# A change to a kernel

A Trainium2 kernel in raw Bass. Each change is traced through the code before it is run; then its result is given, and at the end why.

## The inputs

From the reference program:

~~~python
kernel_name = 'mk_gnn_resnorm_d1_gnn_r8_6d634c'
_drawn_inputs = setup_inputs
def setup_inputs(seed: int=0):
    np.random.seed(seed)
    _w = jnp.asarray
    def _rec_inputs():
        import jax
        import jax.numpy as jnp
        _gk = jax.random.key(seed)
        x = -0.000202 + 1 * jax.random.normal(jax.random.fold_in(_gk, 1), (12500, 64), jnp.float32)
        src = jax.random.randint(jax.random.fold_in(_gk, 2), (400000,), 0, 12500, jnp.int32)
        dst = jnp.minimum((12500 * jax.random.uniform(jax.random.fold_in(_gk, 3), (400000,)) ** 2.0).astype(jnp.int32), 99999)
        _o = jnp.argsort(dst, stable=True)
        src = src[_o]
        dst = dst[_o]
        edge_attr_64 = -8.47137e-05 + 0.99988 * jax.random.normal(jax.random.fold_in(_gk, 11), (400000, 64), jnp.float32)
        return (x, src, dst, edge_attr_64)
    x, src, dst, edge_attr_64 = _rec_inputs()
    def _L0_gnn_setup():
        import jax, jax.numpy as jnp
        import numpy as np
        D = 64
        N_ATOMS = 12500
        N_BONDS = 187500
        def _gated_mlp(x, W1, b1, W2, b2, G1, g1, G2, g2):
            h = jax.nn.silu(x @ W1 + b1)
            h = jax.nn.silu(h @ W2 + b2)
            g = jax.nn.silu(x @ G1 + g1)
            g = jax.nn.sigmoid(g @ G2 + g2)
            return h * g
        key = jax.random.key(seed)
        ks = jax.random.split(key, 8)
        s = 1.0 / np.sqrt(D)
        return {'atom_features': jax.random.normal(ks[0], (N_ATOMS, D), jnp.float32), 'bond_features': jax.random.normal(ks[1], (N_BONDS, D), jnp.float32), 'W1': jax.random.normal(ks[2], (D, D), jnp.float32) * s, 'b1': jnp.zeros((D,), jnp.float32), 'W2': jax.random.normal(ks[3], (D, D), jnp.float32) * s, 'b2': jnp.zeros((D,), jnp.float32), 'G1': jax.random.normal(ks[4], (D, D), jnp.float32) * s, 'g1': jnp.zeros((D,), jnp.float32), 'G2': jax.random.normal(ks[5], (D, D), jnp.float32) * s, 'g2': jnp.zeros((D,), jnp.float32), 'bond_atom_indices': jax.random.randint(ks[6], (N_BONDS, 2), 0, N_ATOMS, jnp.int32)}
    _L0_gnn_all = _L0_gnn_setup()
    _L0_gnn_in = {k: v for k, v in _L0_gnn_all.items() if k in ('W1', 'b1', 'W2', 'b2', 'G1', 'g1', 'G2', 'g2')}
    del _L0_gnn_all
    return {'x': x, 'src': src, 'dst': dst, 'edge_attr_64': edge_attr_64, 'L0_gnn_W1': _L0_gnn_in['W1'], 'L0_gnn_b1': _L0_gnn_in['b1'], 'L0_gnn_W2': _L0_gnn_in['W2'], 'L0_gnn_b2': _L0_gnn_in['b2'], 'L0_gnn_G1': _L0_gnn_in['G1'], 'L0_gnn_g1': _L0_gnn_in['g1'], 'L0_gnn_G2': _L0_gnn_in['G2'], 'L0_gnn_g2': _L0_gnn_in['g2']}
def setup_inputs(seed=0):
    import zlib
    import numpy as np
    out = dict(_drawn_inputs(seed))
    spreads = {'L0_gnn_b1': (0.0, 0.1),
     'L0_gnn_b2': (0.0, 0.1),
     'L0_gnn_g1': (0.0, 0.327),
     'L0_gnn_g2': (0.0, 0.1)}
    factors = {}
    for name, (base, spread) in spreads.items():
        noise = np.random.default_rng([zlib.crc32(name.encode()), seed]).standard_normal(out[name].shape)
        drawn = base * np.exp(spread * noise) if base else spread * noise
        out[name] = jnp.asarray(drawn.astype(out[name].dtype))
    for name, factor in factors.items():
        out[name] = (out[name] * factor).astype(out[name].dtype)
    return out
~~~

## The kernel

This version passes the check below.

~~~python
import numpy as np
import concourse.bass as bass
from concourse import mybir
from contextlib import ExitStack
P = 128
D = 64
NODES = 12500
EDGES = 400000
TILE = 128
TILES = 4
HALF = TILE * TILES
CHUNK = 2 * HALF
BODY = 4
CHUNKS = -(-EDGES // (CHUNK * BODY)) * BODY
HALVES = 2 * CHUNKS
WINDOW = 48
BLOCKS = -(-NODES // P)
NODES_PAD = BLOCKS * P
SUM_COLS = -(-NODES_PAD // WINDOW) * WINDOW
LEAD = 2
SLOTS = 4
ZEROS = SUM_COLS // 3, SUM_COLS * 2 // 3
WINDOWS = SUM_COLS // WINDOW
LAST_BASE = SUM_COLS - WINDOW
FINAL = 7
FINALS = BLOCKS // FINAL
DIRECT = 2
EPS = 1e-5
assert (FINAL + 1) * D <= HALF
assert FINALS * FINAL == BLOCKS and CHUNKS % BODY == 0 and CHUNKS <= HALF
assert BLOCKS == CHUNKS // BODY and FINALS % 2 == 0 and DIRECT == 2
def build(nc, x_nodes, x_edges, dst_firsts, dst_tiles, first_weights, second_weights, b_first, b_second, out):
    fp32, bf16, i32 = mybir.dt.float32, mybir.dt.bfloat16, mybir.dt.int32
    ALU, ACT, AX = mybir.AluOpType, mybir.ActivationFunctionType, mybir.AxisListType
    def exists(c):
        return not isinstance(c, int) or 0 <= c < CHUNKS
    def wait(eng, sem, value):
        if not isinstance(value, int) or value > 0:
            eng.wait_ge(sem, value)
    def pipeline(eng, step):
        for s in range(-LEAD, BODY):
            step(0, s)
        with eng.Fori(1, CHUNKS // BODY - 1) as j:
            for s in range(BODY):
                step(j, s)
        for s in range(BODY + LEAD):
            step(CHUNKS // BODY - 1, s)
    with ExitStack() as ctx:
        def sb(name, shape, dt=fp32):
            return ctx.enter_context(nc.sbuf_tensor(name, shape, dt))
        def ps(name, shape):
            return ctx.enter_context(nc.psum_tensor(name, shape, fp32))
        def sem(name):
            return ctx.enter_context(nc.semaphore(name))
        w1g1 = sb("w1g1", [P, P])
        w2g2 = sb("w2g2", [P, D])
        b1g1 = sb("b1g1", [P, 1])
        bias_in = sb("bias_in", [P, D])
        bias_two = sb("bias_two", [P, 2, D])
        bias_rest = sb("bias_rest", [P, 2, D])
        bias_mid = sb("bias_mid", [P, D], bf16)
        bias_rows = sb("bias_rows", [P, D], bf16)
        bias_ones = sb("bias_ones", [P, D], bf16)
        warm_rows = sb("warm_rows", [P, P], bf16)
        iota = sb("iota", [P, WINDOW])
        fold = sb("fold", [P, D])
        x_in = [sb(f"x_in{s}", [P, HALF]) for s in range(SLOTS)]
        hidden = [sb(f"hidden{s}", [P, 2, HALF]) for s in range(2)]
        silu = [sb(f"silu{s}", [P, 2 * TILES, D]) for s in range(2)]
        gate = [sb(f"gate{s}", [P, 2 * TILES, D]) for s in range(2)]
        msg = [sb(f"msg{s}", [P, 2 * TILES, D]) for s in range(2)]
        onehot = [sb(f"onehot{s}", [P, 2 * TILES, WINDOW]) for s in range(2)]
        dst_t = sb("dst_t", [P, CHUNKS, 2 * TILES], i32)
        dst_first = sb("dst_first", [P, CHUNKS], i32)
        base = sb("base", [P, CHUNKS])
        dst_starts = sb("dst_starts", [1, 2, CHUNKS], i32)
        starts = sb("starts", [1, 2, CHUNKS], i32)
        rel_ends = sb("rel_ends", [P, 2, CHUNKS])
        above = sb("above", [P, CHUNKS])
        outside = sb("outside", [P, HALF], bf16)
        chunk_outside = sb("chunk_outside", [1, CHUNKS], i32)
        most_outside = sb("most_outside", [1, 1], i32)
        rel = sb("rel", [P, CHUNKS, 2 * TILES])
        target = sb("target", [P, 1, 2 * TILES])
        staged = [sb(f"staged{s}", [P, 2, WINDOW]) for s in range(2)]
        sums = sb("sums", [P, SUM_COLS])
        x_t = sb("x_t", [D, P])
        fours = sb("fours", [D, 1])
        y = sb("y", [P, BLOCKS, D])
        sq = [sb(f"sq{s}", [P, FINAL, D]) for s in range(2)]
        stat = sb("stat", [P, 3, BLOCKS])
        eps = sb("eps", [P, 1])
        warm = sb("warm", [1, 1])
        p_first = [ps(f"p_first{s}", [P, 2, HALF]) for s in range(2)]
        p_second = [ps(f"p_second{s}", [P, 2, 2 * TILES, D]) for s in range(2)]
        w1_in, w2_in, b1_in = sem("w1_in"), sem("w2_in"), sem("b1_in")
        x_loaded = [sem(f"x_loaded{s}") for s in range(SLOTS)]
        dst_t_in = sem("dst_t_in")
        firsts_in, starts_in, base_ready, starts_ready = sem("firsts_in"), sem("starts_in"), sem("base_ready"), sem("starts_ready")
        fours_ready, x_t_in, x_scaled, x_added = sem("fours_ready"), sem("x_t_in"), sem("x_scaled"), sem("x_added")
        eps_ready = sem("eps_ready")
        iota_ready, consts = sem("iota_ready"), sem("consts")
        warm_rows_ready, bias_ones_ready, bias_step = sem("warm_rows_ready"), sem("bias_ones_ready"), sem("bias_step")
        first_begun, second_begun, seg_begun = sem("first_begun"), sem("second_begun"), sem("seg_begun")
        sums_zero, sums_third_zero = sem("sums_zero"), sem("sums_third_zero")
        rel_ready, rel_ended = sem("rel_ready"), sem("rel_ended")
        outside_step, outside_counted = sem("outside_step"), sem("outside_counted")
        chunk_outside_ready, most_ready = sem("chunk_outside_ready"), sem("most_ready")
        first_done, hidden_ready = sem("first_done"), sem("hidden_ready")
        second_done, silu_ready, gate_ready = sem("second_done"), sem("silu_ready"), sem("gate_ready")
        onehot_ready, msg_ready = sem("onehot_ready"), sem("msg_ready")
        biased, bias_two_in, bias_in_ready, second_warm = (sem("biased"), sem("bias_two_in"), sem("bias_in_ready"),
                                                           sem("second_warm"))
        w_biased = sem("sweep_biased")
        seg_done, sums_staged, sums_added = sem("seg_done"), sem("sums_staged"), sem("sums_added")
        w_x, w_first = sem("sweep_x"), sem("sweep_first")
        w_hidden, w_second, w_silu, w_gate = sem("sweep_hidden"), sem("sweep_second"), sem("sweep_silu"), sem("sweep_gate")
        w_msg, w_half = sem("sweep_msg"), sem("sweep_half")
        w_target, w_onehot, w_seg, w_added = sem("sweep_target"), sem("sweep_onehot"), sem("sweep_seg"), sem("sweep_added")
        swept = sem("swept")
        fold_done, y_copied = sem("fold_done"), sem("y_copied")
        squared, summed, std_ready, rstd_ready = sem("squared"), sem("summed"), sem("std_ready"), sem("rstd_ready")
        normed, direct_normed = sem("normed"), sem("direct_normed")
        stored = sem("stored")
        def folded(f):
            banks = [p[:, o, :, :].rearrange("p t d -> p (t d)") for p in p_second for o in range(2)]
            banks += [p[:, o, :] for p in p_first for o in range(2)]
            return banks[f % 8][:, 0:FINAL * D]
        def is_direct(f):
            return f % DIRECT == 1
        def directs(f):
            return sum(is_direct(g) for g in range(f + 1))
        def copies(f):
            return f + 1 - directs(f)
        def sweep(eng, chunk_work, sems, before=None, after=None, settle=None, finish=None):
            eng.wait_ge(most_ready, 1)
            most = eng.value_load(most_outside[0:1, 0:1])
            def work():
                if before:
                    before()
                eng.wait_ge(chunk_outside_ready, 1)
                with eng.Fori(0, CHUNKS) as c:
                    wide = eng.value_load(chunk_outside[0:1, bass.ds(c, 1)])
                    with eng.If(wide > 0):
                        chunk_work(c)
                    with eng.Else():
                        settle(c) if settle else eng.drain()
                        for sem, by in sems:
                            eng.sem_inc(sem, by)
                if after:
                    after()
            if finish:
                with eng.If(most < 1):
                    finish()
                with eng.Else():
                    work()
                    finish()
            else:
                with eng.If(most > 0):
                    work()
        def norm(eng, f, source, normed):
            cols = slice(f * FINAL, (f + 1) * FINAL)
            eng.tensor_tensor(y[:, cols, :], source,
                              stat[:, 2, cols].rearrange("p (b o) -> p b o", o=1).broadcast_to([P, FINAL, D]),
                              ALU.mult).then_inc(normed, 1)
        block = ctx.enter_context(nc.Block())
        @block.sync
        def _(sp):
            def load_x(j, s):
                sp.dma_start(x_in[s][:, :], x_edges[:, bass.ds(j * SLOTS + s, 1), :].rearrange("p a n -> p (a n)"))\
                  .then_inc(x_loaded[s], 16)
            def load_dst_t(j):
                part = bass.ds(j * BODY, BODY)
                sp.dma_start(dst_t[:, part, :], dst_tiles[:, part, :]).then_inc(dst_t_in, 16)
            def load_nodes(b):
                sp.dma_start(x_t[:, :], x_nodes[:, bass.ds(b, 1), :].rearrange("d a n -> d (a n)")).then_inc(x_t_in, 16)
            load_x(0, 0)
            load_x(0, 1)
            load_dst_t(0)
            for h in range(2):
                sp.dma_start(dst_first[D * h:D * h + D, :], dst_firsts[h:h + 1].rearrange("o c -> (o c)")
                             .partition_broadcast(D)).then_inc(firsts_in, 16)
            sp.dma_start(dst_starts[:, :, :].rearrange("p h c -> p (h c)"), dst_firsts.rearrange("(o h) c -> o (h c)", o=1))\
              .then_inc(starts_in, 16)
            load_x(0, 2)
            load_x(0, 3)
            for j in range(1, 3):
                for s in range(SLOTS):
                    sp.wait_ge(first_done, (j - 1) * SLOTS + s + 1)
                    load_x(j, s)
                wait(sp, x_added, j - 1)
                load_nodes(j - 1)
                sp.wait_ge(rel_ready, j)
                load_dst_t(j)
            with sp.Fori(3, CHUNKS // SLOTS - 1) as j:
                for s in range(SLOTS):
                    sp.wait_ge(first_done, j * SLOTS + (s + 1 - SLOTS))
                    load_x(j, s)
                sp.wait_ge(x_added, j - 1)
                load_nodes(j - 1)
                sp.wait_ge(rel_ready, j)
                load_dst_t(j)
            for s in range(SLOTS):
                sp.wait_ge(first_done, CHUNKS - 2 * SLOTS + s + 1)
                load_x(CHUNKS // SLOTS - 1, s)
            sp.wait_ge(rel_ready, CHUNKS // BODY - 1)
            load_dst_t(CHUNKS // BODY - 1)
            for b in range(BLOCKS - 2, BLOCKS):
                sp.wait_ge(x_added, b)
                load_nodes(b)
            def chunk_work(c):
                sp.wait_ge(w_added, c * WINDOWS + 1)
                sp.dma_start(x_in[0][:, :], x_edges[:, bass.ds(c, 1), :].rearrange("p a n -> p (a n)"))\
                  .then_inc(w_x, 16)
            def before():
                sp.wait_ge(sums_added, HALVES)
                sp.sem_inc(w_x, 16)
            sweep(sp, chunk_work, [(w_x, 16)], before, settle=lambda c: sp.wait_ge(w_x, c * 16 + 16))
            for f in range(FINALS):
                if is_direct(f):
                    sp.wait_ge(direct_normed, directs(f))
                else:
                    sp.wait_ge(normed, copies(f))
                sp.dma_start(out[:, f * FINAL:(f + 1) * FINAL, :], y[:, f * FINAL:(f + 1) * FINAL, :])\
                  .then_inc(stored, 16)
            sp.wait_ge(stored, 16 * FINALS)
        @block.gpsimd
        def _(pool):
            pool.memset(warm_rows[:, :], 1.0).then_inc(warm_rows_ready, 1)
            pool.memset(bias_ones[:, :], 0.0).then_inc(bias_ones_ready, 1)
            pool.wait_ge(bias_ones_ready, 1)
            for k, rows in enumerate((slice(0, 1), slice(32, 34), slice(D, D + 1), slice(D + 32, D + 34))):
                pool.memset(bias_ones[rows, :], 1.0).then_inc(bias_ones_ready, 1)
                pool.wait_ge(bias_ones_ready, k + 2)
            pool.memset(fours[:, :], 4.0).then_inc(fours_ready, 1)
            pool.memset(eps[:, :], 4 * EPS).then_inc(eps_ready, 1)
            pool.iota(iota[:, :], [[1, WINDOW]], base=0, channel_multiplier=0,
                      allow_small_or_imprecise_dtypes=True).then_inc(iota_ready, 1)
            pool.memset(sums[:, ZEROS[0]:ZEROS[1]], 0.0).then_inc(sums_zero, 1)
            pool.wait_ge(bias_two_in, 16)
            pool.wait_ge(sums_zero, 1)
            for h in range(2):
                rows = slice(D * h, D * h + D)
                pool.tensor_copy(bias_in[rows, :], bias_two[rows, h, :]).then_inc(bias_in_ready, 1)
            pool.wait_ge(bias_in_ready, 2)
            pool.tensor_copy(bias_rows[:, :], bias_in[:, :]).then_inc(bias_step, 1)
            pool.wait_ge(bias_step, 1)
            pool.tensor_tensor(bias_rest[:, 0, :], bias_in[:, :], bias_rows[:, :], ALU.subtract).then_inc(bias_step, 1)
            pool.wait_ge(bias_step, 2)
            pool.tensor_copy(bias_mid[:, :], bias_rest[:, 0, :]).then_inc(bias_step, 1)
            pool.wait_ge(bias_step, 3)
            pool.tensor_tensor(bias_rest[:, 1, :], bias_rest[:, 0, :], bias_mid[:, :], ALU.subtract).then_inc(bias_step, 1)
            pool.wait_ge(bias_step, 4)
            for h in range(2):
                k = D * h + 32
                pool.tensor_copy(bias_rows[k:k + 32, :], bias_rest[k:k + 32, 1, :]).then_inc(bias_step, 1)
                pool.wait_ge(bias_step, 5 + 2 * h)
                pool.tensor_copy(bias_rows[k:k + 1, :], bias_mid[k:k + 1, :]).then_inc(bias_step, 1)
                pool.wait_ge(bias_step, 6 + 2 * h)
            pool.wait_ge(starts_in, 16)
            pool.tensor_scalar(starts[:, :, :], dst_starts[:, :, :], 0.0, float(LAST_BASE), ALU.max, ALU.min)\
                .then_inc(starts_ready, 1)
            pool.memset(sums[:, ZEROS[1]:], 0.0).then_inc(sums_zero, 1)
            def window_starts(c):
                return nc.values_load_multi_w_load_instructions(
                    starts[0:1, :, bass.ds(c, 1)].rearrange("p h o -> p (h o)"), engines=[mybir.EngineType.Pool],
                    min_val=0, max_val=LAST_BASE,
                    skip_runtime_bounds_check_because="bases() clamps every start on the chip")[1]
            def add_nodes(b):
                pool.wait_ge(x_t_in, b * 16 + 16)
                pool.tensor_tensor(x_t[:, :], x_t[:, :], fours[:, :].broadcast_to([D, P]), ALU.mult).then_inc(x_scaled, 1)
                cols = bass.ds(b * P, P)
                pool.wait_ge(x_scaled, b + 1)
                pool.wait_ge(sums_added, b * (2 * BODY) + 4)
                pool.tensor_tensor(sums[0:D, cols], sums[0:D, cols], x_t[:, :], ALU.add).then_inc(x_added, 1)
            def add(b, s):
                c = b * BODY + s
                at = window_starts(c)
                pool.wait_ge(sums_staged, c + 1)
                for h in range(2):
                    if s == 2 and h == 0:
                        pool.wait_ge(x_added, b + 1)
                    wait(pool, sums_added, c * 2 + h)
                    pool.tensor_tensor(sums[:, bass.ds(at[h], WINDOW)], sums[:, bass.ds(at[h], WINDOW)],
                                       staged[s % 2][:, h, :], ALU.add).then_inc(sums_added, 1)
                if s == 1:
                    add_nodes(b)
            pool.wait_ge(sums_zero, 2)
            pool.wait_ge(sums_third_zero, 1)
            pool.wait_ge(fours_ready, 1)
            pool.wait_ge(starts_ready, 1)
            for s in range(BODY):
                add(0, s)
            pool.memset(fold[:, :], -1 / D).then_inc(consts, 1)
            pool.wait_ge(consts, 1)
            for h in range(2):
                pool.affine_select(out=fold[:, :], in_=fold[:, :], compare_op=ALU.not_equal, fill=1 - 1 / D,
                                   base=-D * h, pattern=[[-1, D]], channel_multiplier=1).then_inc(consts, 1)
                pool.wait_ge(consts, 2 + h)
            with pool.Fori(1, CHUNKS // BODY) as j:
                for s in range(BODY):
                    add(j, s)
            for f in range(FINALS):
                if not is_direct(f):
                    pool.wait_ge(rstd_ready, f // 2 + 1)
                    pool.wait_ge(y_copied, copies(f))
                    norm(pool, f, y[:, f * FINAL:(f + 1) * FINAL, :], normed)
        @block.scalar
        def _(act):
            act.dma_start(w1g1[:, :], first_weights).then_inc(w1_in, 16)
            act.dma_start(b1g1[:, :], b_first).then_inc(b1_in, 16)
            act.dma_start(bias_two[:, :, :].rearrange("p k d -> p (k d)"), b_second.rearrange("k d -> (k d)")
                          .partition_broadcast(P)).then_inc(bias_two_in, 16)
            act.wait_ge(warm_rows_ready, 1)
            act.activation(warm[:, :], warm_rows[0:1, 0:1], ACT.Silu)
            act.dma_start(w2g2[:, :], second_weights).then_inc(w2_in, 16)
            def first(s, hidden_ready):
                act.activation(hidden[s % 2][:, :, :], p_first[s % 2][:, :, :], ACT.Silu, bias=b1g1[:, 0:1])\
                   .then_inc(hidden_ready, 1)
            def second(s, silu_ready, gate_ready):
                act.activation(silu[s % 2][:, :, :], p_second[s % 2][:, 0, :, :], ACT.Silu).then_inc(silu_ready, 1)
                act.activation(gate[s % 2][:, :, :], p_second[s % 2][:, 1, :, :], ACT.Tanh, scale=0.5).then_inc(gate_ready, 1)
            def step(j, s):
                c = j * BODY + s
                if exists(c):
                    act.wait_ge(second_done, c + 1)
                    wait(act, msg_ready, c - 1)
                    second(s, silu_ready, gate_ready)
                if exists(c + 2):
                    if isinstance(j, int) and c == -2:
                        act.wait_ge(b1_in, 16)
                    act.wait_ge(first_done, c + 3)
                    first(s + 2, hidden_ready)
            pipeline(act, step)
            def chunk_work(c):
                act.wait_ge(w_first, c + 1)
                first(0, w_hidden)
                act.wait_ge(w_second, c + 1)
                second(0, w_silu, w_gate)
            sweep(act, chunk_work, [(w_hidden, 1), (w_silu, 1), (w_gate, 1)])
            act.activation(warm[:, :], warm_rows[0:1, 0:1], ACT.Sqrt)
            act.wait_ge(eps_ready, 1)
            for f in range(FINALS + 1):
                if f < FINALS:
                    act.wait_ge(fold_done, f + 1)
                    if f >= 2:
                        act.wait_ge(summed, f - 1)
                    act.activation(sq[f % 2][:, :, :].rearrange("p b d -> p (b d)"), folded(f), ACT.Square, scale=0.125)\
                       .then_inc(squared, 1)
                    if not is_direct(f):
                        act.activation(y[:, f * FINAL:(f + 1) * FINAL, :].rearrange("p b d -> p (b d)"), folded(f), ACT.Copy)\
                           .then_inc(y_copied, 1)
                if f and f % 2 == 0:
                    cols = slice((f - 2) * FINAL, f * FINAL)
                    act.wait_ge(summed, f)
                    act.activation(stat[:, 1, cols], stat[:, 0, cols], ACT.Sqrt, bias=eps[:, 0:1]).then_inc(std_ready, 1)
        @block.vector
        def _(dve):
            def hot(s, relative, onehot_ready):
                dve.tensor_tensor(onehot[s % 2][:, :, :],
                                  iota[:, :].rearrange("p (o w) -> p o w", o=1).broadcast_to([P, 2 * TILES, WINDOW]),
                                  relative.rearrange("p h (i o) -> p (h i) o", o=1)
                                  .broadcast_to([P, 2 * TILES, WINDOW]),
                                  ALU.is_equal).then_inc(onehot_ready, 1)
            def message(s, msg_ready):
                dve.scalar_tensor_tensor(msg[s % 2][:, :, :], gate[s % 2][:, :, :], 1.0, silu[s % 2][:, :, :],
                                         ALU.add, ALU.mult).then_inc(msg_ready, 1)
            def preset(biased):
                dve.tensor_copy(p_second[0][:, :, :, :], bias_two[:, :, :].rearrange("p k (o d) -> p k o d", o=1)
                                .broadcast_to([P, 2, 2 * TILES, D])).then_inc(biased, 1)
            def gated(c, s):
                dve.wait_ge(silu_ready, c + 1)
                dve.wait_ge(gate_ready, c + 1)
                message(s, msg_ready)
            def step(j, s):
                c = j * BODY + s
                if isinstance(j, int) and c == -2:
                    dve.memset(sums[:, 0:ZEROS[0]], 0.0).then_inc(sums_third_zero, 1)
                    dve.wait_ge(firsts_in, 32)
                    bases(slice(0, BODY))
                    dve.wait_ge(bias_two_in, 16)
                    dve.wait_ge(second_warm, 1)
                    preset(biased)
                    dve.wait_ge(dst_t_in, 16)
                    dve.wait_ge(base_ready, 1)
                    relative(0)
                    dve.wait_ge(iota_ready, 1)
                if exists(c) and s % 2 == 0:
                    gated(c, s)
                if exists(c - 1):
                    dve.wait_ge(seg_done, c)
                    wait(dve, sums_added, c * 2 - 4)
                    dve.tensor_copy(staged[(s - 1) % 2][:, :, :], p_first[(s - 1) % 2][:, :, 0:WINDOW])\
                       .then_inc(sums_staged, 1)
                if exists(c) and s % 2 == 1:
                    gated(c, s)
                if s % 2 == 0 and exists(c) and exists(c + 2):
                    preset(biased)
                if s == 3 and exists(c + 1):
                    dve.wait_ge(dst_t_in, j * 16 + 32)
                    if isinstance(j, int) and j == 0:
                        dve.wait_ge(base_ready, 2)
                    relative(j + 1)
                if exists(c + 1):
                    if s == 3 or isinstance(j, int) and c == -1:
                        dve.wait_ge(rel_ready, j + 1 + (s + 1) // BODY)
                    hot(s + 1, rel[:, bass.ds(c + 1, 1), :], onehot_ready)
                if exists(c) and s == 0:
                    rel_extremes(j)
                if isinstance(j, int) and c == 1:
                    bases(slice(BODY, CHUNKS))
                if isinstance(j, int) and c == CHUNKS - 3:
                    flag_outside()
                if isinstance(j, int) and c == CHUNKS - 1:
                    most()
            def relative(j):
                chunks = bass.ds(j * BODY, BODY)
                dve.tensor_tensor(rel[:, chunks, :], dst_t[:, chunks, :],
                                  base[:, chunks].rearrange("p (c o) -> p c o", o=1).broadcast_to([P, BODY, 2 * TILES]),
                                  ALU.subtract).then_inc(rel_ready, 1)
            def bases(part):
                dve.tensor_scalar(base[:, part], dst_first[:, part], 0.0, float(LAST_BASE), ALU.max, ALU.min)\
                   .then_inc(base_ready, 1)
            def rel_extremes(j):
                chunks = bass.ds(j * BODY, BODY)
                dve.tensor_reduce(rel_ends[:, 0, chunks], rel[:, chunks, :], AX.X, ALU.max).then_inc(rel_ended, 1)
                dve.tensor_reduce(rel_ends[:, 1, chunks], rel[:, chunks, :], AX.X, ALU.min).then_inc(rel_ended, 1)
            def flag_outside():
                dve.wait_ge(rel_ended, 2 * (CHUNKS // BODY))
                dve.tensor_scalar(above[:, :], rel_ends[:, 0, :], float(WINDOW - 1), None, ALU.is_gt)\
                   .then_inc(outside_step, 1)
                dve.wait_ge(outside_step, 1)
                dve.memset(outside[:, CHUNKS:], 0.0).then_inc(outside_step, 1)
                dve.scalar_tensor_tensor(outside[:, 0:CHUNKS], rel_ends[:, 1, :], 0.0, above[:, :], ALU.is_lt, ALU.add)\
                   .then_inc(outside_step, 1)
            def most():
                dve.wait_ge(outside_counted, 1)
                dve.tensor_copy(chunk_outside[:, :], p_second[0][0:1, 0, :, :].rearrange("p t d -> p (t d)")[:, 0:CHUNKS]).then_inc(chunk_outside_ready, 1)
                dve.tensor_reduce(most_outside[:, :], p_second[0][0:1, 0, :, :].rearrange("p t d -> p (t d)")[:, 0:CHUNKS], AX.X, ALU.max).then_inc(most_ready, 1)
            pipeline(dve, step)
            def chunk_work(c):
                chunk = bass.ds(c, 1)
                dve.wait_ge(w_target, c * (3 + WINDOWS) + 1)
                dve.tensor_scalar(target[:, :, :], rel[:, chunk, :], float(WINDOW), float(1 << 20),
                                  ALU.is_lt, ALU.mult).then_inc(w_target, 1)
                dve.wait_ge(w_target, c * (3 + WINDOWS) + 2)
                dve.scalar_tensor_tensor(target[:, :, :], rel[:, chunk, :], 0.0, target[:, :, :],
                                         ALU.is_ge, ALU.mult).then_inc(w_target, 1)
                dve.wait_ge(w_target, c * (3 + WINDOWS) + 3)
                dve.tensor_tensor(target[:, :, :], target[:, :, :], dst_t[:, chunk, :], ALU.add).then_inc(w_target, 1)
                dve.wait_ge(w_silu, c + 1)
                dve.wait_ge(w_gate, c + 1)
                preset(w_biased)
                message(0, w_msg)
                with dve.Fori(0, WINDOWS) as w:
                    n = c * WINDOWS + w
                    dve.wait_ge(w_target, c * (3 + WINDOWS) + w + 4)
                    hot(0, target[:, :, :], w_onehot)
                    dve.wait_ge(w_onehot, n + 1)
                    dve.tensor_scalar(target[:, :, :], target[:, :, :], float(WINDOW), None, ALU.subtract)\
                       .then_inc(w_target, 1)
                    dve.wait_ge(w_seg, n + 1)
                    window = bass.ds(w * WINDOW, WINDOW)
                    dve.tensor_tensor(sums[:, window], sums[:, window], p_first[1][:, 0, 0:WINDOW], ALU.add)\
                       .then_inc(w_half, 1)
                    dve.wait_ge(w_half, n + 1)
                    dve.tensor_tensor(sums[:, window], sums[:, window], p_first[1][:, 1, 0:WINDOW], ALU.add)\
                       .then_inc(w_added, 1)
            def before():
                dve.wait_ge(sums_added, HALVES)
                preset(w_biased)
                dve.sem_inc(w_added, 1)
                dve.sem_inc(w_target, 1)
            sweep(dve, chunk_work, [(w_target, 3 + WINDOWS), (w_biased, 1), (w_msg, 1), (w_onehot, WINDOWS),
                                    (w_half, WINDOWS), (w_added, WINDOWS)], before,
                  after=lambda: dve.drain().then_inc(swept, 1))
            def variance(f):
                cols = slice(f * FINAL, (f + 1) * FINAL)
                dve.wait_ge(squared, f + 1)
                dve.tensor_reduce(stat[:, 0, cols], sq[f % 2][:, :, :], AX.X, ALU.add).then_inc(summed, 1)
            def inverse(n):
                cols = slice(2 * n * FINAL, (2 * n + 2) * FINAL)
                dve.wait_ge(std_ready, n + 1)
                dve.reciprocal(stat[:, 2, cols], stat[:, 1, cols]).then_inc(rstd_ready, 1)
            def direct(f):
                dve.wait_ge(rstd_ready, f // 2 + 1)
                norm(dve, f, folded(f).rearrange("p (b d) -> p b d", d=D), direct_normed)
            for f in range(FINALS + 1):
                if f < FINALS:
                    variance(f)
                if f and f % 2 == 0:
                    inverse(f // 2 - 1)
                    direct(f - 1)
        @block.tensor
        def _(pe):
            def keep_warm(n):
                for _ in range(n):
                    pe.matmul(p_first[0][:, 0, :], warm_rows[:, :],
                              warm_rows[:, :].rearrange("p (o n) -> p o n", o=1).broadcast_to([P, TILES, P]),
                              start=True, stop=True, skip_group_check=True)
            pe.wait_ge(warm_rows_ready, 1)
            for o in range(2):
                warm = pe.matmul(p_second[0][:, o, :, :].rearrange("p t d -> p (t d)"), warm_rows[:, :],
                                 warm_rows[:, :].rearrange("p (o n) -> p o n", o=1).broadcast_to([P, TILES, P]),
                                 start=True, stop=True, skip_group_check=True)
            warm.then_inc(second_warm, 1)
            keep_warm(6)
            pe.wait_ge(w1_in, 16)
            def first(s, first_done):
                pe.sem_inc(first_begun, 1)
                for h in range(2):
                    rows = slice(D * h, D * h + D)
                    for o in range(2):
                        to = slice(D * o, D * o + D)
                        last = pe.matmul(p_first[s % 2][to, h, :], w1g1[rows, to], x_in[s % SLOTS][rows, :],
                                         start=True, stop=True)
                last.then_inc(first_done, 1)
            def second(s, second_done):
                pe.sem_inc(second_begun, 1)
                for o in range(2 if s % 2 else 0):
                    rows = slice(D * o, D * o + D)
                    for m in range(2):
                        pe.matmul(p_second[s % 2][D * m:D * m + D, o, :, :], bias_ones[rows, :],
                                  bias_rows[rows, :].rearrange("p (o n) -> p o n", o=1).broadcast_to([D, 2 * TILES, D]),
                                  start=True, stop=False, skip_group_check=True)
                for t in range(2 * TILES):
                    edges = slice(t * D, t * D + D)
                    for o in range(2):
                        rows = slice(D * o, D * o + D)
                        for h in range(2):
                            last = pe.matmul(p_second[s % 2][D * h:D * h + D, o, t, :], hidden[s % 2][rows, h, edges],
                                             w2g2[rows, :], start=False, stop=True, skip_group_check=True)
                last.then_inc(second_done, 1)
            def segment(s, p_seg, seg_done):
                pe.sem_inc(seg_begun, 1)
                for t in range(2 * TILES):
                    to = slice(D * (t % 2), D * (t % 2) + D)
                    for h in range(2):
                        edges = slice(D * h, D * h + D)
                        last = pe.matmul(p_seg[to, h, 0:WINDOW], msg[s % 2][edges, t, :], onehot[s % 2][edges, t, :],
                                         start=(t < 2), stop=(t >= 2 * TILES - 2), skip_group_check=True)
                last.then_inc(seg_done, 1)
            def begin():
                for c in range(4):
                    if c > 1:
                        if c == 2:
                            pe.wait_ge(w2_in, 16)
                            pe.wait_ge(biased, 1)
                        if c == 3:
                            pe.wait_ge(bias_ones_ready, 5)
                            pe.wait_ge(bias_step, 8)
                        pe.wait_ge(hidden_ready, c - 1)
                        second(c - 2, second_done)
                    pe.wait_ge(x_loaded[c], 16)
                    first(c, first_done)
            def sums_of(c, s):
                pe.wait_ge(onehot_ready, c + 1)
                pe.wait_ge(msg_ready, c + 1)
                if not isinstance(c, int) or c + 2 < CHUNKS:
                    pe.wait_ge(hidden_ready, c + 3)
                if isinstance(c, int) and c >= CHUNKS - 2:
                    pe.wait_ge(sums_staged, c - 1)
                segment(s, p_first[s % 2], seg_done)
            begin()
            with pe.Fori(0, CHUNKS // BODY - 1) as j:
                for s in range(BODY):
                    c = j * BODY + s
                    sums_of(c, s)
                    if s % 2 == 0:
                        pe.wait_ge(biased, j * (BODY // 2) + (s // 2 + 2))
                    pe.wait_ge(gate_ready, c + 1)
                    second(s + 2, second_done)
                    pe.wait_ge(sums_staged, c + 1)
                    pe.wait_ge(x_loaded[s], j * 16 + 32)
                    first(s + 4, first_done)
            for s in range(BODY):
                c = CHUNKS - BODY + s
                if s == 3:
                    pe.wait_ge(gate_ready, CHUNKS - 1)
                    pe.wait_ge(outside_step, 3)
                    pe.matmul(p_second[0][:, 0, :, :].rearrange("p t d -> p (t d)"), warm_rows[:, :],
                              outside[:, :], start=True, stop=True, skip_group_check=True).then_inc(outside_counted, 1)
                sums_of(c, s)
                if s < 2:
                    if s == 0:
                        pe.wait_ge(biased, CHUNKS // 2)
                    pe.wait_ge(gate_ready, c + 1)
                    second(s + 2, second_done)
            def chunk_work(c):
                pe.wait_ge(w_x, c * 16 + 32)
                first(0, w_first)
                pe.wait_ge(w_hidden, c + 1)
                pe.wait_ge(w_biased, c + 1)
                second(0, w_second)
                with pe.Fori(0, WINDOWS) as w:
                    n = c * WINDOWS + w
                    pe.wait_ge(w_msg, c + 1)
                    pe.wait_ge(w_onehot, n + 1)
                    pe.wait_ge(w_added, n + 1)
                    segment(0, p_first[1], w_seg)
            def finish():
                pe.wait_ge(chunk_outside_ready, 1)
                keep_warm(2)
                pe.wait_ge(consts, 3)
                pe.wait_ge(sums_added, HALVES)
                pe.wait_ge(x_added, BLOCKS)
                for f in range(FINALS):
                    if f >= 8:
                        pe.wait_ge(squared, f - 7)
                        if is_direct(f - 8):
                            pe.wait_ge(direct_normed, directs(f - 8))
                        else:
                            pe.wait_ge(y_copied, copies(f - 8))
                    for b in range(FINAL):
                        n = f * FINAL + b
                        for o in range(2):
                            nodes = slice(n * P + o * D, n * P + (o + 1) * D)
                            last = pe.matmul(folded(f)[o * D:(o + 1) * D, b * D:(b + 1) * D], sums[:, nodes], fold[:, :],
                                             start=True, stop=True, skip_group_check=True)
                    last.then_inc(fold_done, 1)
            sweep(pe, chunk_work, [(w_first, 1), (w_second, 1), (w_seg, WINDOWS)],
                  before=lambda: pe.wait_ge(sums_added, HALVES),
                  after=lambda: pe.wait_ge(swept, 1), finish=finish)
def kernel(x, src, dst, edge_attr_64, L0_gnn_W1, L0_gnn_b1, L0_gnn_W2, L0_gnn_b2,
           L0_gnn_G1, L0_gnn_g1, L0_gnn_G2, L0_gnn_g2):
    import concourse.bacc as bacc
    from concourse.bass_utils import run_bass_kernel_spmd
    f32 = np.float32
    e = np.zeros((CHUNKS * CHUNK, D), f32)
    e[:EDGES] = np.asarray(edge_attr_64)
    d = np.full((CHUNKS * CHUNK,), NODES, np.int32)
    d[:EDGES] = np.asarray(dst)
    n = np.zeros((NODES_PAD, D), f32)
    n[:NODES] = np.asarray(x)
    w1g1 = np.concatenate([np.asarray(L0_gnn_W1), np.asarray(L0_gnn_G1)], 1)
    w2g2 = np.concatenate([np.asarray(L0_gnn_W2), np.asarray(L0_gnn_G2)], 0)
    arrays = {
        "x_nodes": n.T.reshape(D, BLOCKS, P),
        "x_edges": e.reshape(CHUNKS, 2, HALF, D).transpose(1, 3, 0, 2).reshape(P, CHUNKS, HALF),
        "dst_firsts": d.reshape(CHUNKS, 2, HALF)[:, :, 0].T,
        "dst_tiles": d.reshape(CHUNKS, 2, 2 * TILES, D).transpose(1, 3, 0, 2).reshape(P, CHUNKS, 2 * TILES),
        "w_first": np.concatenate([w1g1, w1g1], 0),
        "w_second": w2g2,
        "b_first": np.concatenate([np.asarray(L0_gnn_b1), np.asarray(L0_gnn_g1)]).reshape(P, 1),
        "b_second": np.stack([np.asarray(L0_gnn_b2), np.asarray(L0_gnn_g2)], 0),
    }
    arrays = {k: np.ascontiguousarray(v) for k, v in arrays.items()}
    nc = bacc.Bacc("TRN2", target_bir_lowering=False, num_devices=1)
    args = [nc.dram_tensor(k, v.shape, mybir.dt.from_np(v.dtype), kind="ExternalInput").ap()
            for k, v in arrays.items()]
    out = nc.dram_tensor("out", (P, BLOCKS, D), mybir.dt.float32, kind="ExternalOutput").ap()
    build(nc, *args, out)
    r = run_bass_kernel_spmd(nc, [arrays], core_ids=[0])
    return np.ascontiguousarray(r.results[0]["out"].transpose(1, 0, 2).reshape(NODES_PAD, D)[:NODES])
~~~

## The check

Each version is built for the chip and then run in the instruction-level simulator with its race detector on. The run must end, and the outputs must be finite and agree with the reference within bounds. A version can fail by a data race, a semaphore race, a deadlock, NaN or inf, wrong values, a read of memory that it has not written, or a refusal by the build. The simulator fills memory that was never written with NaN and refuses most reads of bytes that still belong to an earlier tile.

## Change 1, to the kernel above

~~~diff
--- before.py
+++ after.py
@@ -11,6 +11,7 @@
 HALF = TILE * TILES
 CHUNK = 2 * HALF
 BODY = 4
+PRESETS = 3
 CHUNKS = -(-EDGES // (CHUNK * BODY)) * BODY
 HALVES = 2 * CHUNKS
 WINDOW = 48
@@ -326,6 +327,11 @@
                     act.wait_ge(second_done, c + 1)
                     wait(act, msg_ready, c - 1)
                     second(s, silu_ready, gate_ready)
+                if exists(c - 1):
+                    act.wait_ge(seg_done, c)
+                    wait(act, sums_added, c * 2 - 4)
+                    act.activation(staged[(s - 1) % 2][:, :, :], p_first[(s - 1) % 2][:, :, 0:WINDOW], ACT.Copy)\
+                       .then_inc(sums_staged, 1)
                 if exists(c + 2):
                     if isinstance(j, int) and c == -2:
                         act.wait_ge(b1_in, 16)
@@ -365,9 +371,9 @@
             def message(s, msg_ready):
                 dve.scalar_tensor_tensor(msg[s % 2][:, :, :], gate[s % 2][:, :, :], 1.0, silu[s % 2][:, :, :],
                                          ALU.add, ALU.mult).then_inc(msg_ready, 1)
-            def preset(biased):
-                dve.tensor_copy(p_second[0][:, :, :, :], bias_two[:, :, :].rearrange("p k (o d) -> p k o d", o=1)
-                                .broadcast_to([P, 2, 2 * TILES, D])).then_inc(biased, 1)
+            def preset(s, o, biased):
+                dve.tensor_copy(p_second[s % 2][:, o, :, :], bias_two[:, o, :].rearrange("p (k d) -> p k d", k=1)
+                                .broadcast_to([P, 2 * TILES, D])).then_inc(biased, 1)
             def gated(c, s):
                 dve.wait_ge(silu_ready, c + 1)
                 dve.wait_ge(gate_ready, c + 1)
@@ -380,22 +386,21 @@
                     bases(slice(0, BODY))
                     dve.wait_ge(bias_two_in, 16)
                     dve.wait_ge(second_warm, 1)
-                    preset(biased)
+                    for k in range(2):
+                        for o in range(2):
+                            preset(k, o, biased)
                     dve.wait_ge(dst_t_in, 16)
                     dve.wait_ge(base_ready, 1)
                     relative(0)
                     dve.wait_ge(iota_ready, 1)
-                if exists(c) and s % 2 == 0:
+                if exists(c):
+                    presets = (s + 2) % BODY < PRESETS and exists(c + 2)
+                    if presets:
+                        dve.wait_ge(silu_ready, c + 1)
+                        preset(s, 0, biased)
                     gated(c, s)
-                if exists(c - 1):
-                    dve.wait_ge(seg_done, c)
-                    wait(dve, sums_added, c * 2 - 4)
-                    dve.tensor_copy(staged[(s - 1) % 2][:, :, :], p_first[(s - 1) % 2][:, :, 0:WINDOW])\
-                       .then_inc(sums_staged, 1)
-                if exists(c) and s % 2 == 1:
-                    gated(c, s)
-                if s % 2 == 0 and exists(c) and exists(c + 2):
-                    preset(biased)
+                    if presets:
+                        preset(s, 1, biased)
                 if s == 3 and exists(c + 1):
                     dve.wait_ge(dst_t_in, j * 16 + 32)
                     if isinstance(j, int) and j == 0:
@@ -404,6 +409,7 @@
                 if exists(c + 1):
                     if s == 3 or isinstance(j, int) and c == -1:
                         dve.wait_ge(rel_ready, j + 1 + (s + 1) // BODY)
+                    wait(dve, seg_done, c)
                     hot(s + 1, rel[:, bass.ds(c + 1, 1), :], onehot_ready)
                 if exists(c) and s == 0:
                     rel_extremes(j)
@@ -450,7 +456,8 @@
                 dve.tensor_tensor(target[:, :, :], target[:, :, :], dst_t[:, chunk, :], ALU.add).then_inc(w_target, 1)
                 dve.wait_ge(w_silu, c + 1)
                 dve.wait_ge(w_gate, c + 1)
-                preset(w_biased)
+                for o in range(2):
+                    preset(0, o, w_biased)
                 message(0, w_msg)
                 with dve.Fori(0, WINDOWS) as w:
                     n = c * WINDOWS + w
@@ -468,10 +475,11 @@
                        .then_inc(w_added, 1)
             def before():
                 dve.wait_ge(sums_added, HALVES)
-                preset(w_biased)
+                for o in range(2):
+                    preset(0, o, w_biased)
                 dve.sem_inc(w_added, 1)
                 dve.sem_inc(w_target, 1)
-            sweep(dve, chunk_work, [(w_target, 3 + WINDOWS), (w_biased, 1), (w_msg, 1), (w_onehot, WINDOWS),
+            sweep(dve, chunk_work, [(w_target, 3 + WINDOWS), (w_biased, 2), (w_msg, 1), (w_onehot, WINDOWS),
                                     (w_half, WINDOWS), (w_added, WINDOWS)], before,
                   after=lambda: dve.drain().then_inc(swept, 1))
             def variance(f):
@@ -499,12 +507,12 @@
                               warm_rows[:, :].rearrange("p (o n) -> p o n", o=1).broadcast_to([P, TILES, P]),
                               start=True, stop=True, skip_group_check=True)
             pe.wait_ge(warm_rows_ready, 1)
-            for o in range(2):
-                warm = pe.matmul(p_second[0][:, o, :, :].rearrange("p t d -> p (t d)"), warm_rows[:, :],
+            for n in range(4):
+                warm = pe.matmul(p_second[n // 2][:, n % 2, :, :].rearrange("p t d -> p (t d)"), warm_rows[:, :],
                                  warm_rows[:, :].rearrange("p (o n) -> p o n", o=1).broadcast_to([P, TILES, P]),
                                  start=True, stop=True, skip_group_check=True)
             warm.then_inc(second_warm, 1)
-            keep_warm(6)
+            keep_warm(4)
             pe.wait_ge(w1_in, 16)
             def first(s, first_done):
                 pe.sem_inc(first_begun, 1)
@@ -517,7 +525,7 @@
                 last.then_inc(first_done, 1)
             def second(s, second_done):
                 pe.sem_inc(second_begun, 1)
-                for o in range(2 if s % 2 else 0):
+                for o in range(2 if s % BODY >= PRESETS else 0):
                     rows = slice(D * o, D * o + D)
                     for m in range(2):
                         pe.matmul(p_second[s % 2][D * m:D * m + D, o, :, :], bias_ones[rows, :],
@@ -540,16 +548,15 @@
                         last = pe.matmul(p_seg[to, h, 0:WINDOW], msg[s % 2][edges, t, :], onehot[s % 2][edges, t, :],
                                          start=(t < 2), stop=(t >= 2 * TILES - 2), skip_group_check=True)
                 last.then_inc(seg_done, 1)
+            def presets(j, s):
+                return j * (2 * PRESETS) + 2 * (s // BODY * PRESETS + s % BODY + 1)
             def begin():
                 for c in range(4):
                     if c > 1:
                         if c == 2:
                             pe.wait_ge(w2_in, 16)
-                            pe.wait_ge(biased, 1)
-                        if c == 3:
-                            pe.wait_ge(bias_ones_ready, 5)
-                            pe.wait_ge(bias_step, 8)
                         pe.wait_ge(hidden_ready, c - 1)
+                        pe.wait_ge(biased, presets(0, c - 2))
                         second(c - 2, second_done)
                     pe.wait_ge(x_loaded[c], 16)
                     first(c, first_done)
@@ -562,12 +569,14 @@
                     pe.wait_ge(sums_staged, c - 1)
                 segment(s, p_first[s % 2], seg_done)
             begin()
+            pe.wait_ge(bias_ones_ready, 5)
+            pe.wait_ge(bias_step, 8)
             with pe.Fori(0, CHUNKS // BODY - 1) as j:
                 for s in range(BODY):
                     c = j * BODY + s
                     sums_of(c, s)
-                    if s % 2 == 0:
-                        pe.wait_ge(biased, j * (BODY // 2) + (s // 2 + 2))
+                    if (s + 2) % BODY < PRESETS:
+                        pe.wait_ge(biased, presets(j, s + 2))
                     pe.wait_ge(gate_ready, c + 1)
                     second(s + 2, second_done)
                     pe.wait_ge(sums_staged, c + 1)
@@ -582,15 +591,15 @@
                               outside[:, :], start=True, stop=True, skip_group_check=True).then_inc(outside_counted, 1)
                 sums_of(c, s)
                 if s < 2:
-                    if s == 0:
-                        pe.wait_ge(biased, CHUNKS // 2)
+                    if (s + 2) % BODY < PRESETS:
+                        pe.wait_ge(biased, presets(CHUNKS // BODY - 1, s + 2))
                     pe.wait_ge(gate_ready, c + 1)
                     second(s + 2, second_done)
             def chunk_work(c):
                 pe.wait_ge(w_x, c * 16 + 32)
                 first(0, w_first)
                 pe.wait_ge(w_hidden, c + 1)
-                pe.wait_ge(w_biased, c + 1)
+                pe.wait_ge(w_biased, c * 2 + 2)
                 second(0, w_second)
                 with pe.Fori(0, WINDOWS) as w:
                     n = c * WINDOWS + w
@@ -600,6 +609,7 @@
                     segment(0, p_first[1], w_seg)
             def finish():
                 pe.wait_ge(chunk_outside_ready, 1)
+                pe.wait_ge(sums_staged, CHUNKS)
                 keep_warm(2)
                 pe.wait_ge(consts, 3)
                 pe.wait_ge(sums_added, HALVES)
~~~

### Trace

**Step 1. The hunks.**
- `PRESETS = 3` is a new constant.
- ACT `step` gains the copy of `p_first[(s-1)%2][:, :, 0:48]` to `staged`, with waits on `seg_done` and `sums_added`, and increments `sums_staged`.
- `preset(s, o, biased)` now writes one bank, `p_second[s%2][:, o]`.
- DVE start-up makes four presets. DVE `step` loses the staging copy and splits its preset around `gated`.
- DVE gains `wait(dve, seg_done, c)` before `hot`.
- The DVE sweep presets two banks, and its skip amount for `w_biased` becomes 2.
- PE warms all four `p_second` banks and then runs `keep_warm(4)`.
- `second` issues bias matmuls only where `s % 4 == 3`. `presets(j, s)` gives the `biased` targets.
- The `bias_ones_ready` and `bias_step` waits move behind `begin()`. The sweep waits `c*2+2`. `finish` waits `sums_staged` for `CHUNKS`.

**Step 2. Sizes and legality.** CHUNKS = ceil(400000/4096)*4 = 392, so `CHUNKS // BODY` is 98. `p_second[k]` is [128, 2, 8, 64] fp32, 4 KiB, so each `o` is one bank. `bias_two[:, o, :]` is [P, 64], becomes [P, 1, 64], and broadcasts to [P, 8, 64], the shape of the output. ACT reads fp32 PSUM [128, 2, 48] and writes SBUF, which that engine may do.

**Step 3. Do the `biased` counts agree?** DVE gives 4 at start-up. In `step` it presets when `(s+2)%4 < 3`, so at s = 0, 2, 3.
- j = 0: s=0 reaches 6, s=2 reaches 8, s=3 reaches 10.
- PE: `presets(0,0)`=2 and `presets(0,1)`=4 in `begin`; then `presets(0,2)`=6, `presets(0,4)`=2*(3+1)=8, `presets(0,5)`=10.
- j = 50: DVE reaches 306, 308, 310; PE waits 300+6, 300+8, 300+10.
- Last, j = 97: DVE at c=388 reaches 588, and `presets(97,2)` is 582+6=588. At c=390, `exists(392)` is false and PE issues no `second` there.

All targets match, and each names the second increment of its pair, so both banks are filled.

**Step 4. Are the preset banks free?** `preset(s,0)` follows `silu_ready >= c+1`, when ACT has read bank 0 of chunk c; that read itself followed `second_done >= c+1`. `preset(s,1)` follows `gated`, which waits `gate_ready >= c+1`. While the first preset writes bank 0, ACT may be reading bank 1 for Tanh, a different bank. PE's `second(c+2)` waits for `biased` and `gate_ready`. At s=1 no preset runs, and the bias matmuls for chunk 4j+3 stand behind `gate_ready >= c+1`.

**Step 5. Would matmuls without `start` add to the seed?** The Trainium skill's PSUM page says VectorE writes do not change the written bits and that a matmul without `first_mm` adds only where the bit is set. Slot 1 is now seeded by DVE as well. The warm matmuls `for n in range(4)` write all 512 columns on 128 partitions of each of the four banks. `warm.then_inc(second_warm, 1)` sits on the last, and matmuls complete in program order. Chunk 3's bias matmuls use `start=True`, clearing the bits over their own quadrants, then set every column on partitions 0-63 and 64-127 for both `o`. Chunk 5's DVE seed therefore meets set bits. The same holds for every later alternation.

**Step 6. Bias rows.** The first bias matmul is `second(3)` in the loop at c=1. `bias_ones_ready >= 5` and `bias_step >= 8` now precede the loop. `begin` runs only `second(0)` and `second(1)`, which issue none, so PE does not read `bias_rows` earlier.

**Step 7. Staging on ACT.** At step c it copies chunk c-1. `seg_done >= c` means segment c-1 is complete. The slot was last used by chunk c-3, whose two adds bring `sums_added` to 2(c-2) = 2c-4, the value awaited. At c=1 and c=2 that is -2 and 0, skipped; both slots are fresh. At c=3 it is 2, chunk 0's adds. Tail: s=4 gives c=392, `exists(391)` holds, slot (4-1)%2=1, and the total is 392. Pool waits `sums_staged >= c+1`. PE's overwrite by `first(s+4)` waits for `c+1`; the last two segments wait for `c-1`, chunk c-2 in the same slot.

**Step 8. The waits removed from DVE.** The old block carried `seg_done >= c` and `sums_added`.
- `onehot[(s+1)%2]` was last read by segment c-1, and the new `wait(dve, seg_done, c)` covers it directly.
- `msg[s%2]`, written in `gated(c)`, was last read by segment c-2. Step c-1 waited `seg_done >= c-1` before its `hot`, so that segment is finished. For c=391, step 390 runs `hot(391)` and waits 390.
- The `sums_added` wait guarded only `staged`, which DVE no longer writes.

**Step 9. Can the new ACT wait close a cycle?** PE at c needs `hidden_ready >= c+3`, from ACT step c. That step needs `second_done >= c+1` (PE trip c-2), `seg_done >= c` (trip c-1), `sums_added >= 2c-4` (staging of c-3), and `first_done >= c+3` (trip c-2). Later in trip c, `sums_staged >= c+1` comes from ACT step c+1, which needs `second_done >= c+2` from trip c-1, `msg_ready >= c` and the segment just issued. DVE step c needs segment c-1, whose inputs come from DVE step c-1 and ACT step c-1. Every edge points backward. First trip: PE c=0 needs `hidden_ready` 3; ACT step 0 gives it with no staging.

**Step 10. End of main part.** The `outside` matmul needs `gate_ready` 391 (ACT step 390) and `outside_step` 3 (DVE step 389). ACT step 390 needs segment 389, issued earlier. DVE `most` then reads bank 0; no preset for slot 0 follows c=388. `finish` runs `keep_warm(2)` on `p_first[0]`, which ACT's staging of chunk 390 reads. `chunk_outside_ready` no longer covers that read, since DVE no longer does the copying; `pe.wait_ge(sums_staged, CHUNKS)` covers it.

**Step 11. Sweep.** `before` raises `w_biased` to 2, and each chunk or skip adds 2, so chunk c needs 2c+2, as coded. PE's `first(0)` runs after `sums_added >= HALVES`, hence after all staging. The `outside` matmul left bank 0's bits set.

**Step 12. Weighing.** No fault was met. The riskiest new accesses are DVE seeds in slot 1, closed by the four warm matmuls plus full-bank bias matmuls, and `msg` reuse without the old wait, closed by `wait(dve, seg_done, c)` one step earlier. ACT staging against `keep_warm(2)` is closed by the wait in `finish`. The forecast is that the version passes.

Verdict before the run: it passes the check (chance of passing: 91 in 100).

### Result

The version passed the check.

## Why change 1 passed

A near version failed with a data race:

~~~text
PsumBankConflict: PSUM bank conflict (core 0): PE WRITE(p_first0) and the earlier Activation READ(p_first0) both use PSUM bank 0, partitions 0-31, and nothing orders them: the earlier instruction is Activation instruction #1572 and engine PE is only synchronized with Activation instructions through #1571.
Prior Instruction I-674 : ACT Activation wait:S[sums_added]>=778 out=[dt.float32@staged0_set:[[96, 128], [1, 96]]] in=[dt.float32@p_first0_set:[[1024, 128], [512, 2], [1, 48]], 0, 1, 0] func=ActivationFunctionType.Copy  update:S[sums_staged]++1
[cut]
~~~

From that version to this one:

~~~diff
--- before.py
+++ after.py
@@ -610,4 +610,5 @@
             def finish():
                 pe.wait_ge(chunk_outside_ready, 1)
+                pe.wait_ge(sums_staged, CHUNKS)
                 keep_warm(2)
                 pe.wait_ge(consts, 3)
~~~

The easiest place to break is the start of `finish`. `keep_warm(2)` writes `p_first[0][:, 0, :]`, and it stands before `pe.wait_ge(sums_added, HALVES)`. In the kernel before the change, DVE staged chunk 390 and only then ran `most()`, so `chunk_outside_ready` also meant that this read of `p_first[0]` was over. The change moves the staging to ACT, and `chunk_outside_ready` no longer covers this read. `pe.wait_ge(sums_staged, CHUNKS)` waits for all 392 ACT stagings.

The near version differs by that one line. Its message names an ACT Copy from `p_first0` to `staged0` with `wait:S[sums_added]>=778`. From `c * 2 - 4` this is c = 391, which stages chunk 390, and PE was synchronised with ACT one instruction short of it. The writing PE instruction is not printed, but the code leaves only the `keep_warm(2)` matmuls: segment 390 comes before this read, and every later PE write to `p_first[0]` stands behind `pe.wait_ge(sums_added, HALVES)`, which already implies all stagings.

The rule is in the message and in the Trainium skill's PSUM page: two engines on one bank and quadrant must be ordered. That page reports wrong data or error 1004 on the chip; this kernel's case there is not run.

The seeds in slot 1 hold because two of the four warm matmuls set the bits of its two banks, the bias matmuls of every chunk with `s % 4 == 3` set every column again after clearing, and the `biased` targets match.

The trace in hindsight. Step 10 decided it: it found that `chunk_outside_ready` "no longer covers that read" and named the `sums_staged` wait in `finish`, which is exactly the line that the near version lacks. Recounted: `biased` ends at 4 + 97*6 + 2 = 588, equal to `presets(97, 2)` = 582 + 6; staging ends at 392. The pass settles, for the simulator, the doubts of steps 5, 8 and 9 about the seeded bits, the reuse of `msg`, and a cycle through the new ACT wait.

To carry over. When a PSUM read moves to another engine, check every later writer of that bank, warm-up matmuls included: a wait on the old engine's later semaphore may have covered the read without naming it.
